# A change to a kernel

A Trainium2 kernel in raw Bass. Each change is traced through the code before it is run; then its result is given, and at the end why.

## The inputs

From the reference program:

~~~python
kernel_name = 'mk_flamingo_gated_d4_seqx_r8_a62a6b'
~~~

The reference program's inputs, by name, type and shape:

~~~text
x: float32 [32, 64, 128]
ctx_1024: float32 [32, 64, 128]
fside_BxS_0: float32 [32, 64]
mask_BxS2_bk0: bool [32, 64]
g_xattn: float32 [4]
g_ffn: float32 [4]
L0_xattn_Wk_w: float32 [128, 128]
L0_xattn_Wk_b: float32 [128]
L0_xattn_Wv_w: float32 [128, 128]
L0_xattn_Wv_b: float32 [128]
L0_ffn_router_w: float32 [8, 128]
L0_ffn_w1: float32 [8, 128, 512]
L0_ffn_w2: float32 [8, 512, 128]
L1_xattn_qn_w: float32 [128]
L1_xattn_qn_b: float32 [128]
L1_xattn_cn_w: float32 [128]
L1_xattn_cn_b: float32 [128]
L1_xattn_Wq: float32 [128, 128]
L1_xattn_bq: float32 [128]
L1_xattn_Wk: float32 [128, 128]
L1_xattn_bk: float32 [128]
L1_xattn_Wv: float32 [128, 128]
L1_xattn_bv: float32 [128]
L1_xattn_Wo: float32 [128, 128]
L1_xattn_bo: float32 [128]
L1_ffn_wg: float32 [128, 8]
L1_ffn_w1: float32 [8, 128, 512]
L1_ffn_w2: float32 [8, 512, 128]
L2_xattn_tab_g: float32 [128]
L2_xattn_tab_b: float32 [128]
L2_xattn_vid_g: float32 [128]
L2_xattn_vid_b: float32 [128]
L2_xattn_Wq: float32 [128, 768]
L2_xattn_Wk: float32 [128, 768]
L2_xattn_Wv: float32 [128, 768]
L2_xattn_q_g: float32 [768]
L2_xattn_q_b: float32 [768]
L2_xattn_k_g: float32 [768]
L2_xattn_k_b: float32 [768]
L2_xattn_Wo: float32 [768, 128]
L2_xattn_bo: float32 [128]
L2_ffn_weight: float32 [128, 128]
L3_xattn_W_gate: float32 [128, 128]
L3_xattn_b_gate: float32 [128]
L3_xattn_W_lin: float32 [256, 128]
L3_xattn_b_lin: float32 [128]
L3_ffn_ln1_scale: float32 [128]
L3_ffn_ln1_shift: float32 [128]
L3_ffn_wq: float32 [128, 128]
L3_ffn_wk: float32 [128, 128]
L3_ffn_wv: float32 [128, 128]
L3_ffn_wo: float32 [128, 128]
L3_ffn_bo: float32 [128]
L3_ffn_ln2_scale: float32 [128]
L3_ffn_ln2_shift: float32 [128]
L3_ffn_gate_w: float32 [128, 8]
L3_ffn_w1: float32 [8, 128, 256]
L3_ffn_w2: float32 [8, 128, 256]
L3_ffn_w3: float32 [8, 256, 128]
~~~

## The kernel

This version passes the check below. Parts that the changes do not touch are left out, as marked.

~~~python
from contextlib import ExitStack
import numpy as np
import concourse.bass as bass
from concourse import mybir
F32 = mybir.dt.float32
BF16 = mybir.dt.bfloat16
I32 = mybir.dt.int32
U32 = mybir.dt.uint32
U8 = mybir.dt.uint8
ALU = mybir.AluOpType
ACT = mybir.ActivationFunctionType
AX = mybir.AxisListType
P = 128
C = 128
B, SEQ = 32, 64
TOK = B * SEQ
NT = TOK // P
# ... lines 18 to 30 left out
LN_EPS = 1e-5
# ... lines 32 to 37 left out
COL = {n: i for i, n in enumerate(COLS)}
ROWV = ["bv0", "bv1", "bo1", "bo2", "b_gate", "b_lin", "bo3"]
ROW = {n: i for i, n in enumerate(ROWV)}
SQ = ["wq0", "wv0", "wq1", "wk1", "wv1", "wo1", "w_gate", "w_lin_r", "w_lin_h", "wq3", "wk3", "wv3", "wo3", "w_bitT"]
SQI = {n: i for i, n in enumerate(SQ)}
FIRST_LOADS, REST_LOADS = 7, 5
N_PHASES = 8
class Ring:
    def __init__(self, n, lag, body=2):
        self.n, self.lag, self.body = n, lag, body
    def run(self, eng, stages):
        body = self.body
        first = -(-(self.lag + 2) // body) * body
        last = self.n - self.n % body
        def step(i, par):
            for stage, lag in stages:
                t = i - lag
                if isinstance(i, int) and not 0 <= t < self.n:
                    continue
                stage(t, (par - lag) % body)
        for i in range(min(first, self.n + self.lag)):
            step(i, i % body)
        if last > first:
            with eng.Fori(first // body, last // body) as several:
                for par in range(body):
                    step(several * body + par, par)
        for i in range(max(first, last), self.n + self.lag):
            step(i, i % body)
def upto(v, most):
    return min(v, most) if isinstance(v, int) else v
def build(nc, io):
    with ExitStack() as ctx:
        def sb(name, shape, dt=F32):
            return ctx.enter_context(nc.sbuf_tensor(name, shape, dt))
# ... lines 72 to 74 left out
        def sem(name):
            if name not in sems:
                sems[name] = ctx.enter_context(nc.semaphore(name))
            return sems[name]
        x = sb("x", [P, NT, C])
        y3 = sb("y3", [P, NT, C])
        hn = sb("hn", [P, NT, C])
        ctxn = sb("ctxn", [P, NT, C])
# ... lines 83 to 94 left out
        w2 = [sb(f"w2_{n}", [P, NE * HJ * C]) for n in range(2)]
# ... lines 96 to 109 left out
        before = sb("before", [P, P])
        powm = sb("powm", [P, NT])
# ... lines 112 to 116 left out
        spare = sb("spare", [P, TOP2_BLOCKS])
        runmask = sb("runmask", [P, NE, NT])
        tokid = sb("tokid", [P, NT])
        st = sb("st", [P, NT, 6])
        st_a = sb("st_a", [P, NT])
        st_b = sb("st_b", [P, NT])
        st_c = sb("st_c", [P, NT])
        mean = sb("mean", [P, NT])
# ... lines 125 to 131 stand in the diff
        hT = two("hT", [P, P])
        cT = two("cT", [P, P])
        QT = two("QT", [P, P])
        Kb = two("Kb", [P, HPG, P])
        Vb = two("Vb", [P, GROUPS * PAIR, 4, 2, HD])
        headsum = sb("headsum", [P, 2, 2, 2, HD])
        Pr = two("Pr", [P, HEADS * SEQ])
        PT = two("PT", [P, HEADS * SEQ])
# ... lines 140 to 143 left out
        kn = [y3[:, :, :].rearrange("p t c -> p (t c)")[:, u * INNER:(u + 1) * INNER] for u in range(2)]
# ... lines 145 to 189 left out
        xb = [QT2[u % 2][:, (0, 3 * C)[u // 2]:(C, 4 * C)[u // 2]] for u in range(4)]
        xbT = [QT2[u][:, C:2 * C] for u in range(2)]
# ... lines 192 to 194 left out
        yb = [QT2[u % 2][:, (2 * C, 4 * C)[u // 2]:(3 * C, 5 * C)[u // 2]] for u in range(4)]
        hc = OT
        rows_h = nc.dram_tensor("rows_h", (TOK, C), F32).ap()
        rows_tok = nc.dram_tensor("rows_tok", (2 * TOK + ROWS, C), F32).ap()
        bank = ctx.enter_context(nc.psum_tensor("bank", [P, 8, 512], F32))
        flat = bank[:, :, :].rearrange("p b n -> p (b n)")
        block = ctx.enter_context(nc.Block())
# ... lines 202 to 205 left out
        def row(name):
            return rows[0:1, ROW[name], :]
        def tile(buf, t):
            return buf[:, bass.ds(t, 1), :].rearrange("p a c -> p (a c)")
        def at(buf, t):
            return buf[:, bass.ds(t, 1)]
        def toks(buf, t):
            return buf[:, bass.ds(t * P, P)]
# ... lines 214 to 227 stand in the diff
        MOE = ["f0", "f1", "m3"]
        ROUTE = {"f0": 0, "f1": NT, "m3": 2 * NT}
        NBLK = {"f0": TOP2_BLOCKS, "f1": TOP1_BLOCKS, "m3": TOP2_BLOCKS}
        BB = {"f0": 0, "f1": TOP2_BLOCKS, "m3": TOP2_BLOCKS + TOP1_BLOCKS}
        KTOP = {"f0": 2, "f1": 1, "m3": 2}
        SC = {"f0": 0, "f1": 2, "m3": 3}
        HT_READER = {"x2": ("q2_done", 0), }
        HT_READER.update({n: ("v_done", c) for n, c in ATT.items()})
        HT_READER.update({n: ("lg_done", c) for n, c in ROUTE.items()})
        PH = ["x0", "f0", "x1", "f1", "x2", "f2", "x3", "a3", "m3"]
        PHI = {n: i for i, n in enumerate(PH)}
        def phases():
            return PH[:N_PHASES + 1] if N_PHASES >= 8 else PH[:N_PHASES]
        def phase_start(eng, name):
            if PHI[name]:
                eng.wait_ge(sem("phase_done"), PHI[name])
            if name == "f0":
                eng.wait_ge(sem("pool_ready"), 2)
                eng.wait_ge(sem("rest_in"), 16 * REST_LOADS)
        def second_rows(name):
            return ctxn if name == "m3" else y3
# ... lines 249 to 253 left out
        xl3 = Ring(NT, 5, 4)
        bit = Ring(NT, 3)
# ... lines 256 to 274 left out
        def _(sp):
            xv = io["x"].rearrange("(t p) c -> p t c", p=P)
            for q in range(4):
                ts = slice(q * NT // 4, (q + 1) * NT // 4)
                sp.dma_start(x[:, ts, :], xv[:, ts, :]).then_inc(sem(f"x_in{q}"), 16)
# ... lines 280 to 287 left out
            sp.dma_start(ctxn[:, :, :], io["ctx"].rearrange("(t p) c -> p t c", p=P)).then_inc(sem("ctx_in"), 16)
# ... lines 289 to 296 left out
            def expert_weights(k):
# ... lines 298 to 304 left out
                for e in range(NE):
                    sp.dma_start(w2[k][:, e * n * C:(e + 1) * n * C].rearrange("p (j c) -> p j c", c=C),
# ... lines 307 to 309 left out
            for name in phases():
# ... lines 311 to 317 left out
                tiles = 4
                for q in range(NT // tiles):
                    for j in range(KTOP[name]):
                        r = slice(j * TOK + q * tiles * P, j * TOK + (q + 1) * tiles * P)
                        into = hn if j == 0 else second_rows(name)
                        sp.dma_start(into[:, q * tiles:(q + 1) * tiles, :],
                                     rows_tok[r, :].rearrange("(t p) c -> p t c", p=P)).then_inc(sem(f"gathered{q}"), 16)
                if name == "f0":
                    sp.wait_ge(sem("phase_done"), PHI[name] + 1)
                    expert_weights(2)
            sp.wait_ge(sem("phase_done"), len(phases()))
# ... lines 329 to 331 left out
        def _(pool):
            g = nc.gpsimd
            chain = [0]
            def link(ins):
                chain[0] += 1
                ins.then_inc(sem("pool_chain"), 1)
                pool.wait_ge(sem("pool_chain"), chain[0])
# ... lines 339 to 344 left out
            link(g.memset(powm[:, :], -0.5))
# ... lines 346 to 359 left out
            def later_constants():
# ... lines 361 to 372 left out
                count_up(rowid1[:, :], slot[:, 0:1], [[0, 1]], 1, 1)
                count_up(tileid[:, 0, :], slot[:, :], [[1, NT]], 0, 0)
                count_up(tileid[:, 1, :], slot[:, :], [[1, NT]], NT, 0)
                count_up(iotab[:, :], slot_src[:, :].bitcast(I32), [[1, TOP2_BLOCKS]], 0, 0)
                count_up(spare[:, :], slot_src[:, :].bitcast(I32), [[P, TOP2_BLOCKS]], 2 * TOK, 1)
                count_up(iotap[:, :], KT2[0][:, 0:P].bitcast(I32), [[1, P]], 0, 0)
                link(g.memset(runmask[:, :, :], 1.0))
                link(g.memset(runmask[:, :, 0:1], 0.0))
# ... lines 381 to 396 stand in the diff
                        after(pool, sem("v_done"), ATT[name] + t - 1)
                        g.tensor_copy(cT[u][:, :], toks(ctxT, t)).then_inc(sem("cT_ready"), 1)
                    att.run(pool, [(stage, 0)])
                    later_constants()
                if name == "x2":
                    def pow_rows(mv, rr, var, ready):
                        def stage(t, u):
                            pool.wait_ge(sem(var), t + 1)
                            g.tensor_tensor(rr[u][:, :], mv[u][:, 1:2], powm[:, 0:1], ALU.pow).then_inc(sem(ready + "_c"), 1)
# ... lines 406 to 420 left out
                    att2.run(pool, [(pow_rows(qmv, qr, "qvar", "qr_ready"), 1), (pow_rows(kmv, kr, "kvar", "kr_ready"), 1),
                                    (stage_keys, 0), (stage_values, 2), (pnorm, 3)])
                if name == "x3":
                    def keep_ctx(t, u):
                        after(pool, sem("r3_done"), t - 1)
                        g.tensor_copy(cT[u % 2][:, :], tile(ctxn, t)).then_inc(sem("cs3_ready"), 1)
                    def keep_h(t, u):
                        pool.wait_ge(sem("hs_ready"), TB[name] + t + 1)
                        g.tensor_copy(tile(y3, t), hs[u % 2][:, :]).then_inc(sem("hs_kept"), 1)
                    xl3.run(pool, [(keep_h, 0), (keep_ctx, 2)])
                if name in MOE:
# ... lines 432 to 434 left out
                    pre.run(pool, [(keep_h, 0)])
                    pool.wait_ge(sem("slots_ready"), MOE.index(name) + 1)
                    pool.wait_ge(sem("rows_stored"), 16 * (MOE.index(name) + 1))
                    nb, base = NBLK[name], BB[name]
                    ahead = 6
                    for i in range(nb + ahead):
                        if i < nb:
                            after(pool, sem("xbT1"), base + i - 3)
                            g.indirect_dma_start(xb[i % 4], None, rows_h[:, :],
                                                 bass.IndirectOffsetOnAxis(ap=slot_src[:, i:i + 1], axis=0)) \
                                .then_inc(sem(f"xb_in{i % 4}"), 16)
                        if i >= ahead:
                            b = i - ahead
# ... lines 448 to 453 stand in the diff
            act.wait_ge(sem("first_in"), 16 * FIRST_LOADS)
            a.activation(gates[:, :], gates_raw[:, :], ACT.Tanh).then_inc(sem("gates_ready"), 1)
            def evac_hT(name, region, w=None, b=None):
                def stage(t, u):
                    act.wait_ge(sem("t1_done"), TB[name] + t + 1)
                    after(act, sem(HT_READER[name][0]), HT_READER[name][1] + t - 1)
                    if w:
                        ins = a.activation(hT[u][:, :], region, ACT.Identity, bias=col(b), scale=col(w))
# ... lines 462 to 471 left out
            for name in phases():
                phase_start(act, name)
                if name in ATT:
                    base = ATT[name]
                    affine = {"x0": (None, None), "x1": ("qn_w1", "qn_b1"), "a3": ("ln1_w", "ln1_b")}[name]
                    bias_q = {"x0": "bq0", "x1": "bq1", "a3": None}[name]
# ... lines 478 to 493 left out
                    own_ctx = [(stage_ctx("cn_w1", "cn_b1", "v_done", base), 0)] if name == "x1" else []
                    att.run(act, [(evac_PT, 3), (evac_Q, 1), (expo, 2), (evac_hT(name, TO_ps, *affine), 0)] + own_ctx)
                if name == "x2":
# ... lines 497 to 502 left out
                    def scaled_rows(dst, done, gain, shift, ready):
                        def stage(t, u):
                            act.wait_ge(sem(done), t + 1)
# ... lines 506 to 511 left out
                    def norm_rows(dst, src, rr, mv, ready, done, used):
                        def stage(t, u):
                            act.wait_ge(sem(ready), t + 1)
                            after(act, sem(used), t - 1)
                            a.activation(dst[u].rearrange("p (k n) -> p k n", k=2), src, ACT.Identity,
                                         bias=mv[u][:, 0:1], scale=rr[u][:, 0:1]).then_inc(sem(done), 1)
# ... lines 518 to 531 left out
                    att2.run(act, [(scaled_rows(KT2, "ktr2", "kg", "kb", "KT2_first"), 2),
# ... lines 533 to 536 left out
                if name == "f2":
# ... lines 538 to 541 left out
                    bit.run(act, [(evac_bT, 1)])
                if name == "x3":
                    def expo(t, u):
                        act.wait_ge(sem("m3_ready"), 2 * (t + 1))
                        after(act, sem("pt3_done"), t - 1)
                        for b in range(PAIR):
                            half = slice(b * SEQ, (b + 1) * SEQ)
# ... lines 549 to 562 left out
                    def tanh_l(t, u):
                        act.wait_ge(sem("l3_done"), t + 1)
                        after(act, sem("x3_upd"), t - 1)
# ... lines 566 to 570 left out
                    xl3.run(act, [(evac_PT3, 2), (expo, 1), (evac_rT, 3), (sig, 1), (evac_h, 0), (tanh_l, 4)])
                if name in MOE:
                    affine = ("ln2_w", "ln2_b") if name == "m3" else (None, None)
                    n = MOE.index(name)
# ... lines 575 to 577 left out
                    pre.run(act, [(evac_hT(name, TO_ps, *affine), 0)] + [(evac_z, 3)] * (name == "f0"))
                    act.wait_ge(sem("gate_in"), n + 1)
                    if name == "f1":
# ... lines 581 to 589 left out
                    def evac_xbT(b, u):
                        act.wait_ge(sem("xbT1"), base + b + 1)
                        after(act, sem("h_done"), base + b - 1)
                        if name == "m3":
# ... lines 594 to 597 left out
                    def hidden(b, u):
                        act.wait_ge(sem("h_done"), base + b + 1)
                        if name == "m3":
                            after(act, sem("g3_prod"), b - 1)
                            a.activation(G[u % 2][:, 0:HID3], bank[:, u % 2, 0:HID3], ACT.Silu).then_inc(sem("g_act"), 1)
                        else:
                            after(act, sem("gtr_done"), base + b - 1)
                            fn = ACT.Gelu if name == "f0" else ACT.Relu
                            a.activation(G[u % 2][:, :], bank[:, u % 2, :], fn).then_inc(sem("g_act"), 1)
                    def evac_y(b, u):
                        act.wait_ge(sem("yps_done"), base + b + 1)
                        after(act, sem(f"yb_out{u}"), 4 * (base + b - u))
                        a.activation(yb[u], bank[:, 4 + u % 2, 0:C], ACT.Copy).then_inc(sem("yb_ready"), 1)
                    late = blocks_lag(name)
                    Ring(nb, late, 4).run(act, [(evac_xbT, 0), (hidden, 1), (evac_y, late)])
        @block.tensor
        def _(pe):
# ... lines 615 to 617 left out
            def t1(name, region):
                def stage(t, u):
# ... lines 620 to 623 left out
                    if name == "x2":
# ... lines 625 to 627 left out
            for name in phases():
                phase_start(pe, name)
                if name in ATT:
                    base = ATT[name]
                    wq, wk, wv = {"x0": ("wq0", "wv0", "wv0"), "x1": ("wq1", "wk1", "wv1"), "a3": ("wq3", "wk3", "wv3")}[name]
                    def qkv(t, u):
                        src = hT if name == "a3" else cT
                        pe.wait_ge(sem("hT_ready"), TB[name] + t + 1)
                        mm(Q_ps, sq(wq), hT[u][:, :], start=True, stop=True)
                        if name != "a3":
                            pe.wait_ge(sem("cT_ready"), base + t + 1)
                        mm(K_ps, sq(wk), src[u][:, :], start=True, stop=True)
                        for b in range(PAIR):
                            for half in range(2):
                                v_out = V_ps[half * SEQ:(half + 1) * SEQ, :].rearrange("p (m b f) -> p b m f", b=PAIR, m=GROUPS)
                                ins = mm(v_out[:, b, :, :],
                                         src[u][:, b * SEQ:(b + 1) * SEQ], sq(wv), start=True, stop=True)
                        ins.then_inc(sem("v_done"), 1)
                    def scores(g):
                        def stage(t, u):
# ... lines 648 to 651 left out
                            if name == "x1":
# ... lines 653 to 655 left out
                            if name == "a3":
# ... lines 657 to 659 left out
                            rows32 = slice(32 * g, 32 * g + 32)
                            for b in range(PAIR):
                                half = slice(b * SEQ, (b + 1) * SEQ)
                                ins = mm(S_att[half, g, :], QT[u][rows32, half], Kb[u][rows32, :, half],
                                         start=name == "x0", stop=True, skip_group_check=name != "x0")
# ... lines 665 to 678 left out
                    def values(t, u):
# ... lines 680 to 682 left out
                        for r in range(2):
                            for m in range(GROUPS):
                                f32 = slice(32 * m, 32 * m + 32)
# ... lines 686 to 688 left out
                        for b in range(PAIR):
                            for r in range(2):
                                for m in range(GROUPS):
                                    f32 = slice(32 * m, 32 * m + 32)
# ... lines 693 to 697 left out
                    def project(t, u):
                        pe.wait_ge(sem("O_ready"), base + t + 1)
                        if name == "x0":
                            nc.tensor.transpose(OY_ps, OT[u][:, :], ident[:, :]).then_inc(sem("y_done"), 1)
                            return
                        i = {"x1": 1, "a3": 3}[name]
                        mm(OY_ps, OT[u][:, :], sq(f"wo{i}"), start=True, stop=False)
                        mm(OY_ps, ones[0:1, :], row(f"bo{i}"), start=False, stop=True).then_inc(sem("y_done"), 1)
                    att.run(pe, [(qkv, 1), (values, 3), (scores(0), 1), (scores(1), 1), (transpose_P(0), 2),
                                 (t1(name, TO_ps), 0), (scores(2), 1), (transpose_P(1), 2), (transpose_P(2), 2),
                                 (scores(3), 1), (project, 3), (transpose_P(3), 2)])
                if name == "x2":
# ... lines 710 to 734 left out
                    def transpose_rows(src, ready, freed, done):
                        def stage(t, u):
                            pe.wait_ge(sem(ready), t + 1)
                            freed(t)
                            for i in range(CH2):
                                ins = nc.tensor.transpose(C2[:, i // 3, (i % 3) * P:(i % 3 + 1) * P],
                                                          src[u][:, i * P:(i + 1) * P], ident[:, :])
                            ins.then_inc(sem(done), 1)
                        return stage
                    def await_scores2(t, u):
# ... lines 745 to 747 left out
                        after(pe, sem("x2_upd"), t - 1)
                    def scores2(t, u):
                        for i in range(CH2):
                            for p in range(2):
                                for b in range(PAIR):
                                    half = slice(b * SEQ, (b + 1) * SEQ)
                                    hrow = slice(p * DH2, (p + 1) * DH2)
                                    tok = slice(i * P + b * SEQ, i * P + (b + 1) * SEQ)
# ... lines 756 to 758 left out
                    def values2(t, u):
# ... lines 760 to 763 left out
                        for i in range(CH2):
                            for p in range(2):
                                m, hf = i // 2, i % 2
                                for b in range(PAIR):
                                    krow = slice(hf * SEQ, (hf + 1) * SEQ)
# ... lines 769 to 774 left out
                    def project2(t, u):
                        pe.wait_ge(sem("OT2_ready"), t + 1)
                        pe.wait_ge(sem("sub2"), upto(t + 2, NT))
                        after(pe, sem("x2_upd"), t)
# ... lines 779 to 784 left out
                    att2.run(pe, [
# ... lines 786 to 791 left out
                if name == "f2":
# ... lines 793 to 800 left out
                    def yb_(t, u):
                        pe.wait_ge(sem("bT_ready"), t + 1)
                        after(pe, sem("xb_upd"), t)
                        mm(bank[:, 1, 0:C], bitT[u][:, :], wbit[:, :], start=True, stop=True).then_inc(sem("yb_done"), 1)
                    bit.run(pe, [(tb, 1), (yb_, 2)])
                if name == "x3":
# ... lines 807 to 828 left out
                    xl3.run(pe, [(pt3, 2), (gate_scores, 1), (r3, 3), (t1(name, TO_ps), 0), (l3, 4)])
                if name in MOE:
                    k = MOE.index(name)
# ... lines 832 to 839 left out
                    pre.run(pe, [(t1(name, TO_ps), 0)] + [(t1_ctx, 3)] * (name == "f0") + [(logits, 1)])
# ... lines 841 to 857 left out
                    def expert(b, u):
                        if name == "f1":
                            return (b - u % 2) * (nj * C // 2)
                        e = nc.tensor.value_load(blke[0:1, bass.ds(b, 1)], min_val=0, max_val=NE - 1)
                        return e * (nj * C)
# ... lines 863 to 866 left out
                    def hid(b, u):
                        off = expert(b, u) * (HID // (nj * C))
                        pe.wait_ge(sem("xbT_ready"), base + b + 1)
                        after(pe, sem("g_act"), base + b - 1)
                        if name == "m3":
# ... lines 872 to 874 left out
                    def tg(b, u):
                        src_g = G3 if name == "m3" else G
                        pe.wait_ge(sem("g3_prod" if name == "m3" else "g_act"), (0 if name == "m3" else base) + b + 1)
# ... lines 878 to 882 left out
                    def down(b, u):
# ... lines 884 to 886 left out
                        for j in range(nj):
                            ins = mm(bank[:, 4 + u % 2, 0:C], GT[u % 2][:, j * P:(j + 1) * P], w2[k][:, bass.ds(off + j * C, C)],
                                     start=j == 0, stop=j == nj - 1)
                        ins.then_inc(sem("yps_done"), 1)
                    late = blocks_lag(name)
                    Ring(nb, late, 4).run(pe, [(tblk, 0), (tg, late - 1), (hid, 1), (down, late)])
        @block.vector
        def _(dve):
            v = nc.vector
            chain = [0]
            def link(ins):
                chain[0] += 1
                ins.then_inc(sem("dve_chain"), 1)
# ... lines 900 to 953 stand in the diff
            def gf(layer):
                return gates[:, 4 + layer:5 + layer]
            def mask_rows():
                link(v.tensor_copy(maskf[:, :, :].rearrange("b t s -> b (t s)"),
                                   maskraw[:, :, :].rearrange("b t s -> b (t s)").bitcast(U8)))
                link(v.tensor_reduce(maskall[:, :], maskf[:, :, :], AX.X, ALU.min))
                link(v.tensor_tensor(maskf[:, :, 0], maskf[:, :, 0], maskall[:, :], ALU.subtract))
                link(v.tensor_scalar(maskrow[:, :, :], maskf[:, :, :], NEG, None, ALU.mult))
# ... lines 962 to 968 stand in the diff
                    dve.wait_ge(sem("gates_ready"), 1)
                if name in ATT:
                    base = ATT[name]
                    bias_k = {"x0": "bk0", "x1": "bk1", "a3": None}[name]
                    bias_v = {"x0": 0, "x1": 1, "a3": None}[name]
                    def keys(t, u):
                        dve.wait_ge(sem("QT_ready"), base + t + 1)
                        after(dve, sem("s_done"), base + t - 1)
# ... lines 977 to 980 left out
                    def vals(t, u):
                        dve.wait_ge(sem("QT_ready"), base + t + 1)
                        after(dve, sem("pv_done"), base + t - 1)
                        for half in range(2):
                            r = slice(half * SEQ, (half + 1) * SEQ)
# ... lines 986 to 999 left out
                    def subtract(t, u):
# ... lines 1001 to 1004 left out
                        v.tensor_tensor(Pr[u][:, :].rearrange("p (g h k) -> p g h k", g=GROUPS, h=HPG), s4(u), mb,
                                        ALU.subtract).then_inc(sem("sub_done"), 1)
# ... lines 1007 to 1012 left out
                    def update(t, u):
                        dve.wait_ge(sem("y_done"), base + t + 1)
                        dve.wait_ge(sem("pv_done"), base + upto(t + 2, NT))
                        if name == "a3":
                            ins = v.tensor_tensor(tile(y3, t), OY_ps, tile(y3, t), ALU.add)
                        else:
                            ins = v.scalar_tensor_tensor(tile(x, t), OY_ps, gx({"x0": 0, "x1": 1}[name]), tile(x, t),
                                                         ALU.mult, ALU.add)
                        ins.then_inc(sem("x_upd"), 1)
                    def keep_rows(t, u):
                        v.tensor_scalar(tile(y3, t), tile(x, t), at(mean, t), at(rs1, t), ALU.subtract, ALU.mult) \
                            .then_inc(sem("y3_kept"), 1)
# ... lines 1025 to 1034 stand in the diff
                    def bn_rows(ps, stt, mv, done, ready, var_sem):
                        def stage(t, u):
                            dve.wait_ge(sem(done), t + 1)
                            after(dve, sem(ready), t - 1)
                            for k in range(2):
                                v.bn_stats(stt[u][:, k, :], ps[:, k, :]).then_inc(sem(var_sem + "_c"), 1)
                            dve.wait_ge(sem(var_sem + "_c"), 4 * t + 2)
                            v.memset(aggr_gap[:, :], 0.0)
                            v.bn_aggr(mv[u][:, :], stt[u][:, :, :].rearrange("p k s -> p (k s)")) \
# ... lines 1044 to 1047 left out
                            v.tensor_scalar(mv[u][:, 1:2], mv[u][:, 1:2], LN_EPS, None, ALU.add).then_inc(sem(var_sem), 1)
                            dve.wait_ge(sem(var_sem + "_c"), 4 * t + 4)
                        return stage
                    def scaled_rows(dst, done, gain, shift, ready):
                        def stage(t, u):
                            dve.wait_ge(sem(done), t + 1)
# ... lines 1054 to 1061 left out
                    def row_max2(t, u):
# ... lines 1063 to 1068 left out
                        v.tensor_tensor(Pr[u][:, 0:INNER].rearrange("p (a i k) -> p a i k", a=2, i=CH2), s4b(), mb,
                                        ALU.subtract).then_inc(sem("sub2"), 1)
                    def sums2(t, u):
                        dve.wait_ge(sem("exp2"), t + 1)
                        v.tensor_reduce(mx[u][:, 0:H2], Pr[u][:, 0:INNER].rearrange("p (h k) -> p h k", h=H2), AX.X,
                                        ALU.add).then_inc(sem("sum2"), 1)
                        dve.wait_ge(sem("sum2"), t + 1)
                        after(dve, sem("pn2"), t - 1)
                        v.reciprocal(rinv[u][:, 0:H2], mx[u][:, 0:H2]).then_inc(sem("rinv2"), 1)
                    def update2(t, u):
                        dve.wait_ge(sem("y2_done"), t + 1)
                        v.scalar_tensor_tensor(tile(x, t), Y2_ps, gx(2), tile(x, t), ALU.mult, ALU.add) \
                            .then_inc(sem("x2_upd"), 1)
# ... lines 1082 to 1088 stand in the diff
                if name == "f2":
                    link(v.tensor_reduce(wstat[:, 0:1], sq("w_bitT"), AX.X, ALU.add, apply_absolute_value=True))
                    v.engine_nop().then_inc(sem("wabs"), 1)
                    dve.wait_ge(sem("wsum"), 1)
                    link(v.tensor_scalar(wstat[:, 1:2], bank[:, 7, 0:1], 1.0 / (C * C), BIT_EPS, ALU.mult, ALU.add))
                    link(v.reciprocal(wstat[:, 2:3], wstat[:, 1:2]))
                    link(v.tensor_scalar(wbtmp[:, :], sq("w_bitT"), wstat[:, 2:3], ROUND, ALU.mult, ALU.add))
                    link(v.tensor_scalar(wbtmp[:, :], wbtmp[:, :], ROUND, -1.0, ALU.subtract, ALU.max))
# ... lines 1097 to 1104 stand in the diff
                        v.tensor_reduce(bits[u][:, 0:1], hs[u][:, :], AX.X, ALU.max, apply_absolute_value=True).then_inc(c, 1)
                        dve.wait_ge(c, 6 * t + 1)
                        v.tensor_scalar(bits[u][:, 1:2], bits[u][:, 0:1], BIT_EPS, None, ALU.add).then_inc(c, 1)
                        dve.wait_ge(c, 6 * t + 2)
                        v.reciprocal(bits[u][:, 2:3], bits[u][:, 1:2]).then_inc(c, 1)
                        v.tensor_tensor(bits[u][:, 3:4], bits[u][:, 1:2], wstat[:, 3:4], ALU.mult).then_inc(c, 1)
                        dve.wait_ge(c, 6 * t + 4)
                        v.tensor_scalar(hs[u][:, :], hs[u][:, :], bits[u][:, 2:3], 127.0, ALU.mult, ALU.mult).then_inc(c, 1)
                        dve.wait_ge(c, 6 * t + 5)
                        v.tensor_scalar(hs[u][:, :], hs[u][:, :], 127.0, ROUND, ALU.min, ALU.add).then_inc(c, 1)
                        dve.wait_ge(c, 6 * t + 6)
                        after(dve, sem("bt_done"), t - 1)
                        v.tensor_scalar(bitq[u][:, :], hs[u][:, :], ROUND, -128.0, ALU.subtract, ALU.max) \
                            .then_inc(sem("bitq_ready"), 1)
                        dve.wait_ge(sem("bitq_ready"), t + 1)
                    def updateb(t, u):
# ... lines 1121 to 1127 stand in the diff
                    def max3(t, u):
                        dve.wait_ge(sem("s3_done"), t + 1)
                        after(dve, sem("exp3"), 2 * (t - 1))
                        for b in range(PAIR):
                            half = slice(b * SEQ, (b + 1) * SEQ)
                            v.tensor_reduce(sm3[u % 2][half, 0:1], bank[half, 1, half], AX.X, ALU.max, negate=True) \
                                .then_inc(sem("m3_ready"), 1)
                    def norm3(t, u):
# ... lines 1136 to 1139 left out
                    def update3x(t, u):
                        c = sem("x3_chain")
                        dve.wait_ge(sem("hn3"), t + 1)
                        dve.wait_ge(sem("hs_kept"), t + 1)
                        v.scalar_tensor_tensor(hn3[u % 2], hn3[u % 2], at(pw, t), tile(y3, t), ALU.mult, ALU.subtract) \
                            .then_inc(c, 1)
                        dve.wait_ge(sem("th3"), t + 1)
                        v.tensor_scalar(tile(hn, t), tile(hn, t), 0.5, 0.5, ALU.mult, ALU.add).then_inc(c, 1)
                        dve.wait_ge(c, 4 * t + 2)
                        v.tensor_tensor(tmp3[u % 2], tile(hn, t), hn3[u % 2], ALU.mult).then_inc(c, 1)
                        dve.wait_ge(c, 4 * t + 3)
                        v.tensor_tensor(tmp3[u % 2], tmp3[u % 2], tile(y3, t), ALU.add).then_inc(c, 1)
# ... lines 1152 to 1158 stand in the diff
                    k = MOE.index(name)
                    def take_logits(t, u):
# ... lines 1161 to 1167 stand in the diff
                    pre.run(dve, [(norm(name, xs, ("hn_kept", ROUTE[name])), 0)] + [(norm_ctx, 3)] * (name == "f0")
                            + [(take_logits, 2)])
                    dve.wait_ge(sem("lg_ready"), ROUTE[name] + NT)
                    def over_e(m):
                        return m.unsqueeze(2).to_broadcast([P, NT, NE])
                    def over_t(m):
                        return m.unsqueeze(1).to_broadcast([P, NT, NE])
                    def first_max(scores, best, onehot):
# ... lines 1176 to 1182 left out
                    if KTOP[name] == 2:
# ... lines 1184 to 1187 left out
                        v.tensor_tensor(wt[1][:, :], rm[1][:, :], rm[0][:, :], ALU.subtract).then_inc(sem("gate_in"), 1)
                    else:
                        link(v.tensor_copy(ohs[:, :, :], oh[0][:, :, :]))
                        v.engine_nop().then_inc(sem("oh_ready"), 1)
                        v.tensor_tensor(rt[:, :, :], lg[:, :, :], over_e(rm[0][:, :]), ALU.subtract) \
                            .then_inc(sem("gate_in"), 1)
                    gate = gf({"f0": 0, "f1": 1, "m3": 3}[name])
# ... lines 1195 to 1210 left out
                    link(v.tensor_tensor(rn[:, :, :], rscan[:, :, :], rn[:, :, :], ALU.subtract))
                    link(v.tensor_tensor(rt[:, :, :], cnt, rn[:, :, :].rearrange("p e t -> p t e"), ALU.add))
                    if KTOP[name] == 2:
# ... lines 1214 to 1217 left out
                        link(v.tensor_tensor(blk[:, 2, :], blk[:, 1, :], blk[:, 0, :], ALU.subtract))
# ... lines 1219 to 1225 left out
                    for j in range(KTOP[name]):
                        link(v.tensor_tensor(lg2[:, :, :], rt[:, :, :], oh[j][:, :, :], ALU.mult))
                        link(v.tensor_reduce(slotf[:, :], lg2[:, :, :], AX.X, ALU.add))
                        if KTOP[name] == 1:
# ... lines 1230 to 1235 left out
                            link(v.tensor_tensor(slotf[:, :], slotf[:, :], rk[:, :], ALU.subtract))
# ... lines 1237 to 1259 left out
                    link(v.tensor_scalar(g0, g0, 1.0, 0.0, ALU.subtract, ALU.max))
                    link(v.tensor_scalar(g2, g0, float(TOK), -float(TOK), ALU.is_ge, ALU.mult))
                    link(v.tensor_tensor(slot_src[:, 0:nb], g0, g2, ALU.add))
                    link(v.tensor_tensor(g0, g0, spare[:, 0:nb], ALU.subtract))
# ... lines 1264 to 1271 left out
                            .then_inc(sem("g3_prod"), 1)
                    def evac_GT(b, u):
                        dve.wait_ge(sem("gtr_done"), base + b + 1)
                        after(dve, sem("yps_done"), base + b - 1)
                        w = HID if k < 2 else HID3
                        v.tensor_copy(GT[u][:, 0:w], bank[:, 2 + u, 0:w]).then_inc(sem("GT_ready"), 1)
                    late = blocks_lag(name)
                    Ring(nb, late).run(dve, [(evac_GT, late - 1)] + [(product3, 1)] * (name == "m3"))
# ... lines 1280 to 1285 stand in the diff
                        dve.wait_ge(sem(f"gathered{q}"), 16 * (SC[name] + KTOP[name]))
                        ts = slice(q * tiles, (q + 1) * tiles)
                        for j in range(KTOP[name]):
                            rowsj = hn if j == 0 else second
                            link(v.tensor_tensor(rowsj[:, ts, :], rowsj[:, ts, :],
                                                 wt[j][:, ts].unsqueeze(2).to_broadcast([P, tiles, C]), ALU.mult))
                            link(v.tensor_tensor(x[:, ts, :], x[:, ts, :], rowsj[:, ts, :], ALU.add))
# ... lines 1293 to 1298 stand in the diff
    from concourse.bass_utils import run_bass_kernel_spmd
    a = {k: np.asarray(v) for k, v in inputs.items()}
    xi, ci = a["x"].reshape(TOK, C), a["ctx_1024"].reshape(TOK, C)
    vec = {"bq0": "L0_xattn_Wk_b", "bk0": "L0_xattn_Wv_b", "qn_w1": "L1_xattn_qn_w", "qn_b1": "L1_xattn_qn_b",
           "cn_w1": "L1_xattn_cn_w", "cn_b1": "L1_xattn_cn_b", "bq1": "L1_xattn_bq", "bk1": "L1_xattn_bk",
           "tab_g": "L2_xattn_tab_g", "tab_b": "L2_xattn_tab_b", "vid_g": "L2_xattn_vid_g", "vid_b": "L2_xattn_vid_b",
           "ln1_w": "L3_ffn_ln1_scale", "ln1_b": "L3_ffn_ln1_shift", "ln2_w": "L3_ffn_ln2_scale",
           "ln2_b": "L3_ffn_ln2_shift"}
# ... lines 1307 to 1311 left out
    square = [a["L0_xattn_Wk_w"].T, a["L0_xattn_Wv_w"].T] + [a[f"L1_xattn_{n}"].T for n in ("Wq", "Wk", "Wv", "Wo")] + [
        a["L3_xattn_W_gate"], a["L3_xattn_W_lin"][:C], a["L3_xattn_W_lin"][C:]] + [
            a[f"L3_ffn_{n}"] for n in ("wq", "wk", "wv", "wo")] + [a["L2_ffn_weight"].T]
    arrays = {
        "x": xi, "ctx": ci, "ctxT": ci.T, "cols": np.stack(columns, 1), "rows": np.stack(rowv), "wsq": np.stack(square),
# ... lines 1317 to 1329 left out
    io["out"] = nc.dram_tensor("out_dram", (TOK, C), F32, kind="ExternalOutput").ap()
    build(nc, io)
    r = run_bass_kernel_spmd(nc, [feed], core_ids=[0])
    return r.results[0]["out_dram"].reshape(B, SEQ, C)
~~~

## The check

Each version is built for the chip and then run in the instruction-level simulator with its race detector on. The run must end, and the outputs must be finite and agree with the reference within bounds. A version can fail by a data race, a semaphore race, a deadlock, NaN or inf, wrong values, a read of memory that it has not written, or a refusal by the build. The simulator fills memory that was never written with NaN and refuses most reads of bytes that still belong to an earlier tile.

## Change 1, to the kernel above

~~~diff
--- before.py
+++ after.py
@@ -125,7 +125,9 @@
         var = sb("var", [P, NT])
         veps = sb("veps", [P, NT])
         rs = sb("rs", [P, NT])
+        veps1 = sb("veps1", [P, NT])
         rs1 = sb("rs1", [P, NT])
+        st_ctx = sb("st_ctx", [P, NT, 6])
         meanc = sb("meanc", [P, NT])
         rsc = sb("rsc", [P, NT])
         hs = two("hs", [P, C])
@@ -214,14 +216,19 @@
         def after(eng, s, n):
             if not isinstance(n, int) or n > 0:
                 eng.wait_ge(s, n)
-        LNS = [("x0", False), ("f0", False), ("ctx", False), ("x1", True), ("f1", False), ("x2", True), ("f2", False),
-               ("x3", False), ("a3", True), ("m3", False)]
-        POW = {}
+        TWICE = ("x1", "x2", "a3")
+        EARLY = 3 * NT // 4
+        STATS = ["x0", "f0", "x1", "f1", "x2", "f2", "x3", "a3", "m3"]
+        TILES_OF = {"all": slice(0, NT), "early": slice(0, EARLY), "late": slice(EARLY, NT)}
+        VARS, POWS = {}, {}
         n = 0
-        for name, twice in LNS:
-            POW[name] = n
-            n += 2 if twice else 1
-        LNI = {name: i for i, (name, _) in enumerate(LNS)}
+        for name in STATS:
+            for part in ["all"] if name == "x0" else ["early", "late"]:
+                n += 2 if name == "a3" else 1
+                VARS[name, part], POWS[name, part] = len(VARS) + 1, n
+            if name == "f0":
+                n += 1
+                VARS["ctx", "all"], POWS["ctx", "all"] = len(VARS) + 1, n
         LOOPS = ["x0", "f0", "x1", "f1", "x2", "x3", "a3", "m3"]
         TB = {name: NT * i for i, name in enumerate(LOOPS)}
         ATT = {"x0": 0, "x1": NT, "a3": 2 * NT}
@@ -381,16 +388,18 @@
                 for u in range(2):
                     link(g.memset(P3[u][:, :], 0.0))
                 g.engine_nop().then_inc(sem("pool_ready"), 1)
-            def powers(name, count):
-                for k in range(count):
-                    pool.wait_ge(sem("var_ready"), POW[name] + k + 1)
-                    g.tensor_tensor((rsc if name == "ctx" else rs)[:, :], veps[:, :], powm[:, :], ALU.pow) \
-                        .then_inc(sem("rstd_ready"), 1)
+            def powers(name, part):
+                ts = TILES_OF[part]
+                pool.wait_ge(sem("var_ready"), VARS[name, part])
+                g.tensor_tensor((rsc if name == "ctx" else rs)[:, ts], veps[:, ts], powm[:, ts], ALU.pow) \
+                    .then_inc(sem("rstd_ready"), 1)
+                if name == "a3":
+                    g.tensor_tensor(rs1[:, ts], veps1[:, ts], powm[:, ts], ALU.pow).then_inc(sem("rstd_ready"), 1)
             for name in phases():
                 phase_start(pool, name)
-                powers(name, 2 if dict(LNS)[name] else 1)
+                powers(name, "all" if name == "x0" else "late")
                 if name == "f0":
-                    powers("ctx", 1)
+                    powers("ctx", "all")
                 if name == "x0":
                     pool.wait_ge(sem("ctxT_in"), 16)
                     def stage(t, u):
@@ -448,6 +457,8 @@
                             pool.wait_ge(sem("yb_ready"), base + b + 1)
                             g.indirect_dma_start(rows_tok[:, :], bass.IndirectOffsetOnAxis(ap=slot_dst[:, b:b + 1], axis=0),
                                                  yb[b % 4], None).then_inc(sem(f"yb_out{b % 4}"), 16)
+                if name != phases()[-1]:
+                    powers(PH[PHI[name] + 1], "early")
         @block.scalar
         def _(act):
             a = nc.scalar
@@ -900,54 +911,55 @@
                 dve.wait_ge(sem("dve_chain"), chain[0])
             def tile_stats(src, t):
                 v.bn_stats(tile(st, t), tile(src, t)).then_inc(sem("bn_done"), 1)
-            def next_stats(src, updated, base=0):
+            def next_stats(name, src, updated, base=0):
+                done = []
                 def stage(t, u):
                     dve.wait_ge(sem(updated), base + t + 1)
                     tile_stats(src, t)
+                    if isinstance(t, int) and t >= EARLY and not done and name != phases()[-1]:
+                        done.append(t)
+                        row_scales(PH[PHI[name] + 1], "early")
                 return stage
-            def stats(name, src, meanwhile=None):
-                i, twice = LNI[name], dict(LNS)[name]
-                mn = meanc if name == "ctx" else mean
-                if name == "x0":
-                    for q in range(4):
-                        dve.wait_ge(sem(f"x_in{q}"), 16)
-                        for t in range(q * NT // 4, (q + 1) * NT // 4):
-                            tile_stats(src, t)
+            parts = [0]
+            def row_scales(name, part):
+                ts = TILES_OF[part]
+                mn, sums = (meanc, st_ctx) if name == "ctx" else (mean, st)
                 if name == "ctx":
-                    dve.wait_ge(sem("ctx_in"), 16)
-                    with dve.Fori(0, NT // 4) as t4:
-                        for k in range(4):
-                            tile_stats(src, t4 * 4 + k)
-                dve.wait_ge(sem("bn_done"), (i + 1) * NT)
-                v.tensor_tensor(st_a[:, :], st[:, :, 1], st[:, :, 4], ALU.add).then_inc(sem("st_parts"), 1)
-                v.tensor_tensor(st_b[:, :], st[:, :, 1], st[:, :, 4], ALU.subtract).then_inc(sem("st_parts"), 1)
-                v.tensor_tensor(st_c[:, :], st[:, :, 2], st[:, :, 5], ALU.add).then_inc(sem("st_parts"), 1)
-                dve.wait_ge(sem("st_parts"), 3 * (i + 1))
-                link(v.tensor_scalar(mn[:, :], st_a[:, :], 0.5, None, ALU.mult))
-                link(v.scalar_tensor_tensor(st_b[:, :], st_b[:, :], 0.25, st_b[:, :], ALU.mult, ALU.mult))
-                link(v.scalar_tensor_tensor(var[:, :], st_c[:, :], 1.0 / C, st_b[:, :], ALU.mult, ALU.add))
-                if name == "ctx":
-                    dve.wait_ge(sem("rstd_ready"), POW["f0"] + 1)
-                v.tensor_scalar(veps[:, :], var[:, :], LN_EPS, None, ALU.add).then_inc(sem("var_ready"), 1)
-                if name == "ctx":
-                    return
-                if meanwhile:
-                    meanwhile()
-                dve.wait_ge(sem("rstd_ready"), POW[name] + 1)
-                if twice:
-                    link(v.tensor_copy(rs1[:, :], rs[:, :]))
-                    link(v.tensor_tensor(st_a[:, :], var[:, :], rs1[:, :], ALU.mult))
-                    link(v.tensor_tensor(st_b[:, :], st_a[:, :], rs1[:, :], ALU.mult))
-                    v.tensor_scalar(veps[:, :], st_b[:, :], LN_EPS, None, ALU.add).then_inc(sem("var_ready"), 1)
-                    dve.wait_ge(sem("rstd_ready"), POW[name] + 2)
-                    link(v.tensor_tensor(rs[:, :], rs[:, :], rs1[:, :], ALU.mult))
+                    dve.wait_ge(sem("ctx_summed"), NT)
+                    dve.wait_ge(sem("rstd_ready"), POWS["f0", "late"])
+                else:
+                    dve.wait_ge(sem("bn_done"), NT * STATS.index(name) + ts.stop)
+                parts[0] += 3
+                v.tensor_tensor(st_a[:, ts], sums[:, ts, 1], sums[:, ts, 4], ALU.add).then_inc(sem("st_parts"), 1)
+                v.tensor_tensor(st_b[:, ts], sums[:, ts, 1], sums[:, ts, 4], ALU.subtract).then_inc(sem("st_parts"), 1)
+                v.tensor_tensor(st_c[:, ts], sums[:, ts, 2], sums[:, ts, 5], ALU.add).then_inc(sem("st_parts"), 1)
+                dve.wait_ge(sem("st_parts"), parts[0])
+                link(v.tensor_scalar(mn[:, ts], st_a[:, ts], 0.5, None, ALU.mult))
+                link(v.scalar_tensor_tensor(st_b[:, ts], st_b[:, ts], 0.25, st_b[:, ts], ALU.mult, ALU.mult))
+                link(v.scalar_tensor_tensor(var[:, ts], st_c[:, ts], 1.0 / C, st_b[:, ts], ALU.mult, ALU.add))
+                if name in TWICE:
+                    link(v.tensor_scalar(veps1[:, ts], var[:, ts], LN_EPS, None, ALU.add))
+                    v.scalar_tensor_tensor(veps[:, ts], veps1[:, ts], LN_EPS, var[:, ts], ALU.mult, ALU.add) \
+                        .then_inc(sem("var_ready"), 1)
+                else:
+                    v.tensor_scalar(veps[:, ts], var[:, ts], LN_EPS, None, ALU.add).then_inc(sem("var_ready"), 1)
+            def await_scales(name, t):
+                part = "all" if name == "x0" else "early" if isinstance(t, int) and t < EARLY else "late"
+                dve.wait_ge(sem("rstd_ready"), POWS[name, part])
+            def late_scales(name, t):
+                if name != "x0" and isinstance(t, int) and t == 0:
+                    row_scales(name, "late")
+                    if name == "f0":
+                        row_scales("ctx", "all")
             def norm(name, xs, also=None):
                 def stage(t, u):
+                    await_scales(name, t)
                     after(dve, sem("t1_done"), TB[name] + t - 1)
                     if also:
                         after(dve, sem(also[0]), also[1] + t - 1)
                     v.tensor_scalar(hs[u % 2][:, :], tile(xs, t), at(mean, t), at(rs, t), ALU.subtract, ALU.mult) \
                         .then_inc(sem("hs_ready"), 1)
+                    late_scales(name, t)
                 return stage
             def gx(layer):
                 return gates[:, layer:layer + 1]
@@ -962,7 +974,12 @@
             for name in phases():
                 phase_start(dve, name)
                 xs = y3 if name == "m3" else x
-                stats(name, xs, {"f0": lambda: stats("ctx", ctxn), "x1": mask_rows}.get(name))
+                if name == "x0":
+                    for q in range(4):
+                        dve.wait_ge(sem(f"x_in{q}"), 16)
+                        for t in range(q * NT // 4, (q + 1) * NT // 4):
+                            tile_stats(x, t)
+                    row_scales(name, "all")
                 if name == "x0":
                     dve.wait_ge(sem("pool_ready"), 1)
                     dve.wait_ge(sem("first_in"), 16 * FIRST_LOADS)
@@ -1025,10 +1042,14 @@
                     def update3(t, u):
                         dve.wait_ge(sem("y3_kept"), t + 1)
                         update(t, u)
+                    def ctx_stats(t, u):
+                        dve.wait_ge(sem("ctx_in"), 16)
+                        v.bn_stats(tile(st_ctx, t), tile(ctxn, t)).then_inc(sem("ctx_summed"), 1)
                     a3 = name == "a3"
                     att.run(dve, [(row_max, 2), (norm(name, xs), 0), (subtract, 2), (keys, 1), (vals, 1)]
                             + [(keep_rows, 0)] * a3 + [(update3 if a3 else update, 4), (normalise, 3),
-                                                       (next_stats(y3 if a3 else x, "x_upd", base), 4)])
+                                                       (next_stats(name, y3 if a3 else x, "x_upd", base), 4)]
+                            + [(ctx_stats, 4)] * (name == "x0"))
                     dve.wait_ge(sem("x_upd"), base + NT)
                     v.engine_nop().then_inc(sem("phase_done"), 1)
                 if name == "x2":
@@ -1082,7 +1103,7 @@
                     att2.run(dve, [(update2, 5), (bn_rows(A2, qst, qmv, "q2_done", "qn_ready", "qvar"), 1),
                                    (bn_rows(B2, kst, kmv, "k2_done", "kn_ready", "kvar"), 1),
                                    (scaled_rows(KT2, "ktr2", "kg", "kb", "KT2_second"), 2), (row_max2, 3),
-                                   (norm(name, xs), 0), (next_stats(x, "x2_upd"), 5), (sums2, 3),
+                                   (norm(name, xs), 0), (next_stats(name, x, "x2_upd"), 5), (sums2, 3),
                                    (scaled_rows(QT2, "qtr2", "qg", "qb", "QT2_second"), 1)])
                     dve.wait_ge(sem("x2_upd"), NT)
                     v.engine_nop().then_inc(sem("phase_done"), 1)
@@ -1097,8 +1118,10 @@
                     v.tensor_scalar(wbit[:, :], wbtmp[:, :], 1.0, None, ALU.min).then_inc(sem("wbit_ready"), 1)
                     link(v.scalar_tensor_tensor(wstat[:, 3:4], wstat[:, 1:2], 1.0 / 127.0, gf(2), ALU.mult, ALU.mult))
                     def normb(t, u):
+                        await_scales(name, t)
                         v.tensor_scalar(hs[u][:, :], tile(x, t), at(mean, t), at(rs, t), ALU.subtract, ALU.mult) \
                             .then_inc(sem("bit_rows"), 1)
+                        late_scales(name, t)
                     def quant(t, u):
                         c = sem("bit_chain")
                         dve.wait_ge(sem("bit_rows"), t + 1)
@@ -1121,7 +1144,7 @@
                         dve.wait_ge(sem("yb_done"), t + 1)
                         v.scalar_tensor_tensor(tile(x, t), bank[:, 1, 0:C], bits[u][:, 3:4], tile(x, t), ALU.mult,
                                                ALU.add).then_inc(sem("xb_upd"), 1)
-                    bit.run(dve, [(normb, 0), (updateb, 3), (quant, 1), (next_stats(x, "xb_upd"), 3)])
+                    bit.run(dve, [(normb, 0), (updateb, 3), (quant, 1), (next_stats(name, x, "xb_upd"), 3)])
                     dve.wait_ge(sem("xb_upd"), NT)
                     v.engine_nop().then_inc(sem("phase_done"), 1)
                 if name == "x3":
@@ -1152,7 +1175,7 @@
                         dve.wait_ge(c, 4 * t + 4)
                         v.scalar_tensor_tensor(tile(x, t), tmp3[u % 2], gx(3), tile(x, t), ALU.mult, ALU.add) \
                             .then_inc(sem("x3_upd"), 1)
-                    xl3.run(dve, [(norm(name, xs, ("hs_kept", 0)), 0), (max3, 1), (update3x, 5), (norm3, 1), (next_stats(x, "x3_upd"), 5)])
+                    xl3.run(dve, [(norm(name, xs, ("hs_kept", 0)), 0), (max3, 1), (update3x, 5), (norm3, 1), (next_stats(name, x, "x3_upd"), 5)])
                     dve.wait_ge(sem("x3_upd"), NT)
                     v.engine_nop().then_inc(sem("phase_done"), 1)
                 if name in MOE:
@@ -1161,7 +1184,7 @@
                         dve.wait_ge(sem("lg_done"), ROUTE[name] + t + 1)
                         v.tensor_copy(tile(lg, t), L_ps).then_inc(sem("lg_ready"), 1)
                     def norm_ctx(t, u):
-                        dve.wait_ge(sem("rstd_ready"), POW["ctx"] + 1)
+                        dve.wait_ge(sem("rstd_ready"), POWS["ctx", "all"])
                         after(dve, sem("tc_done"), t - 1)
                         v.tensor_scalar(hc[u][:, :], tile(ctxn, t), at(meanc, t), at(rsc, t), ALU.subtract, ALU.mult) \
                             .then_inc(sem("hc_ready"), 1)
@@ -1280,6 +1303,8 @@
                     if name == "m3":
                         dve.wait_ge(sem("t1_done"), TB[name] + NT)
                         link(v.scalar_tensor_tensor(x[:, :, :], y3[:, :, :], gate, x[:, :, :], ALU.mult, ALU.add))
+                    if name == "f0":
+                        mask_rows()
                     second = second_rows(name)
                     tiles = 4
                     for q in range(NT // tiles):
@@ -1293,6 +1318,8 @@
                         if name != "m3":
                             for t in range(q * tiles, (q + 1) * tiles):
                                 tile_stats(x, t)
+                            if (q + 1) * tiles == EARLY and name != phases()[-1]:
+                                row_scales(PH[PHI[name] + 1], "early")
                     v.engine_nop().then_inc(sem("phase_done"), 1)
 def kernel(**inputs):
     import concourse.bacc as bacc
~~~

### Trace

1. The hunks in diff order.
- SBUF gains `veps1` [P,16] and `st_ctx` [P,16,6], that is 64 and 384 bytes per partition.
- `LNS`/`POW`/`LNI` become `STATS`, `TILES_OF`, `VARS`, `POWS`, with `EARLY = 12`.
- Pool `powers` works on column slices and, for `a3`, also writes `rs1`. The late part runs at phase start, and the next phase's early part at phase end.
- DVE `stats` becomes `row_scales`, `await_scales` and `late_scales`; `next_stats` triggers the early part.
- The phase head computes `x0` statistics alone.
- `ctx_stats` (lag 4, semaphore `ctx_summed`) joins the `x0` ring.
- The x2, f2 and x3 rings pass `name`; `normb` gains the waits.
- `norm_ctx` waits on `POWS["ctx","all"]`.
- `mask_rows` moves from the head of x1 to the f0 tail, and MOE tails call `row_scales` after q = 2.

2. Count tables. The loop gives VARS: x0 1, f0 early 2, f0 late 3, ctx 4, x1 5 and 6, f1 7 and 8, x2 9 and 10, f2 11 and 12, x3 13 and 14, a3 15 and 16, m3 17 and 18. POWS is the same through x3, then a3 16 and 18, m3 19 and 20. DVE emits x0, f0 early (x0 tail), f0 late and ctx (at f0's t = 0), x1 early (f0 tail), and so on, which is the same order. Pool emits `powers("x0","all")`, f0 early at the end of x0, then f0 late and ctx at the start of f0, again the same order. For a3 each Pool call increments `rstd_ready` twice and POWS names the second. Only Pool increments `rstd_ready` and only DVE increments `var_ready`, so each threshold has one meaning.

3. Does the early part get emitted exactly once? It needs an integer t >= 12.
- `Ring.run` with n = 16 and body 2 leaves i = 16 upward in the epilogue. Lag 4 gives t = 12 at i = 16.
- Lag 5 (x2) gives t = 12 at i = 17.
- `bit` (lag 3) has t = 13 at i = 16.
- `xl3`, body 4, has `first` = 8 and `last` = 16; lag 5 gives t = 12 at i = 17.
- No prologue t reaches 12. `done` stops a second call. `att`'s own definition is left out, but its stages go to lag 4, so its epilogue must reach i = 19.
- MOE phases: (q+1)*4 == 12 at q = 2, once.

4. `bn_done`. In x0, 16 statistics come from the load, and 13 more exist when t = 12 has been issued. f0 early waits for 16*1+12 = 28, which 29 covers. f0 late waits for 32, all issued in x0. x1 early waits for 32+12 = 44: after q = 2 of f0, 12 are added to 32. The ctx statistics no longer count here: they use `ctx_summed`, and the index of x1 in `STATS` is 2 without ctx. m3 early waits for 16*8+12 = 140; a3 has added 13 to 128. All are met by earlier instructions of the same queue, so no cycle arises.

5. `st_parts` and `link` are build-time counters. Could they be emitted inside a Fori body? `late_scales` demands an integer t == 0, which is i = 0; `next_stats` demands an integer t; the MOE loop is plain Python. So each call is emitted once, in program order, and `parts[0]` grows by three as three increments follow.

6. Waits for the scales. In the first trips norm takes integer t < 12 and waits for the early value; at t = 0 it then emits the late calculation. A middle trip in the Fori has a symbolic t and waits for the late value, which is already satisfied on every further trip. The last norm tile, t = 15, lies in that Fori. Late columns are therefore never read before Pool's late pow.

7. Is there a deadlock between Pool and DVE? At f0: Pool passes `phase_start`, then waits for `var_ready` 3. DVE runs norm t = 0 (needs `rstd_ready` 2, given at the end of x0 by Pool), emits f0 late (3), then the ctx call waits for `ctx_summed` 16 and `rstd_ready` 3. Pool gives 3 without any further DVE action, then waits for `var_ready` 4, which DVE gives. `norm_ctx` waits for 4. In other phases Pool's early call ends the phase, and it needs only the DVE tail, which does not wait on that call. DVE's `phase_done` comes after its early call without needing Pool's answer. Closed.

8. Overwrite of `veps`. ctx writes all 16 columns: early columns were read by pow 2, awaited at t = 0, and late ones by pow 3, awaited in `row_scales`. x1 early writes columns 0..11 after `norm_ctx` waited for pow 4. Elsewhere early columns are rewritten at a phase tail after t = 0 awaited their pow; late columns are rewritten at the next phase's t = 0 after the Fori awaited theirs. `veps1` is read by Pool only for a3: early columns are written in x3, late ones at a3's t = 0, and nothing writes it afterwards.

9. Overwrite of `mean` and `rs`. At an x0 tail, columns 0..11 of `mean` are rewritten while the ring still runs. Printed readers are norm, in f2 `normb` and, in a3, `keep_rows`, all at lag 0, all issued before i = 16, all on DVE. The Trainium skill gives VectorE a strict FIFO queue, so the `st_parts` wait in `row_scales`, on sums issued behind those reads, covers them before `mean` is rewritten, and the chain of completed `link` instructions lies between those reads and the `var_ready` that lets Pool write `rs`. In a3 the `keep_rows` at t = 0 follows norm in the list, and `late_scales` touches only columns 12..15. `rs1` is not written for m3.

10. Read after write on DVE. The skill warns that the pipeline drain does not make a same-engine dependent read safe. In `row_scales` the three sums are awaited by `st_parts`; `mn`, `st_b`, `var`, `veps1` all go through `link`, so the `veps` instruction reads finished data. `mean` is linked before any norm. `st` is covered by `bn_done`, `st_ctx` by `ctx_summed`.

11. Formula for double normalising. The old product is (var+e)^-0.5 times (var/(var+e)+e)^-0.5, which is (var + e(var+e))^-0.5. The new line gives `veps1*LN_EPS + var`, the same quantity. The old `rs1` equals `veps1^-0.5`, now made by Pool for a3, whose printed `keep_rows` is its reader. Other readers among left-out lines cannot be checked.

12. `ctx_stats`. It reads `ctxn` after `ctx_in` 16; SP issues that load. All 16 tiles are written in `st_ctx` through lag 4, before f0's first read. Its bn_stats operands have the old tile shapes, so they are legal. The Pool pow slices are SBUF to SBUF with two tensor inputs, as GPSIMD may take.

13. `mask_rows` in f0. `maskraw` must be loaded: f0's `phase_start` waits for every `rest_in` load, and the old site in x1 had no later load wait. The result precedes f0's `phase_done`, so x1 readers see it. Do `maskf` or `maskrow` share bytes with buffers that ACT or Pool still use at the f0 tail? Their declarations are left out; nothing printed shows such sharing.

14. Other overlaps. `pw`'s declaration is left out; were it to share a statistics column, the late write would precede its use and the early write would follow update3x of tiles 0..11. Space growth is 448 bytes per partition, and the total cannot be formed.

15. Weighing: all counters, slices and cross-engine waits agree. The riskiest new access is Pool's write of `rs[:, 0:12]` during the previous phase's tail, closed by `pool.wait_ge(sem("var_ready"), VARS[name, part])` behind the DVE reads. The remaining doubt is the unseen mask buffers. The forecast is a pass.

Verdict before the run: it passes the check (chance of passing: 80 in 100).

### Result

The version passed the check.

## Why change 1 passed

A near version deadlocked:

~~~text
DeadlockException: Deadlock detected!
simulate(): machine quiescent with 13 timeline(s) still parked — deadlock:
  Core 0: DVE waits for PL, PL waits for DVE.
  The program has branches, so an instruction said to be still to come may never run.
  Core 0: DVE is stuck at I-8833 (EventSemaphore, just before kernel.py:933): hn_kept (Sem110) is 0 and must be >= 1. PL I-318 (TensorCopy, kernel.py:443) would add 1, but comes 2 instructions after I-314, where PL is stuck; 23 more instructions would add to it.
[cut]
~~~

From that version to this one:

~~~diff
--- before.py
+++ after.py
@@ -945,18 +945,20 @@
                     v.tensor_scalar(veps[:, ts], var[:, ts], LN_EPS, None, ALU.add).then_inc(sem("var_ready"), 1)
             def await_scales(name, t):
-                if name != "x0" and isinstance(t, int) and t == 2:
+                part = "all" if name == "x0" else "early" if isinstance(t, int) and t < EARLY else "late"
+                dve.wait_ge(sem("rstd_ready"), POWS[name, part])
+            def late_scales(name, t):
+                if name != "x0" and isinstance(t, int) and t == 0:
                     row_scales(name, "late")
                     if name == "f0":
                         row_scales("ctx", "all")
-                part = "all" if name == "x0" else "early" if isinstance(t, int) and t < EARLY else "late"
-                dve.wait_ge(sem("rstd_ready"), POWS[name, part])
             def norm(name, xs, also=None):
                 def stage(t, u):
+                    await_scales(name, t)
                     after(dve, sem("t1_done"), TB[name] + t - 1)
                     if also:
                         after(dve, sem(also[0]), also[1] + t - 1)
-                    await_scales(name, t)
                     v.tensor_scalar(hs[u % 2][:, :], tile(xs, t), at(mean, t), at(rs, t), ALU.subtract, ALU.mult) \
                         .then_inc(sem("hs_ready"), 1)
+                    late_scales(name, t)
                 return stage
             def gx(layer):
@@ -1120,4 +1122,5 @@
                         v.tensor_scalar(hs[u][:, :], tile(x, t), at(mean, t), at(rs, t), ALU.subtract, ALU.mult) \
                             .then_inc(sem("bit_rows"), 1)
+                        late_scales(name, t)
                     def quant(t, u):
                         c = sem("bit_chain")
~~~

The riskiest point is the order of two waits across Pool and DVE. At phase start Pool runs `powers(name, "late")`, which blocks on `pool.wait_ge(sem("var_ready"), VARS[name, part])`. Its `pre.run(pool, [(keep_h, 0)])` comes afterwards on the same queue. DVE must therefore publish the late variance before any DVE wait that needs `keep_h`.

The near version called `row_scales(name, "late")` at t = 2, after `after(dve, sem(also[0]), also[1] + t - 1)`. In f0, `ROUTE` is 0, so at t = 2 that wait asks for `hn_kept` >= 0 + 2 - 1 = 1. This is the wait in the message. Pool's TensorCopy I-318 would supply the 1, but lies two instructions behind I-314. I-314 is likely the late pow waiting for `var_ready` 3: the ctx pow and the copy are the two instructions that follow. Each engine waited for the other.

Here `late_scales` runs after the norm of t = 0. There the target is -1, so `after` emits no wait; at t = 1 it is 0, again none. For f0 the norm of t = 0 needs from Pool only the early pow, which Pool issued in the previous phase. So `var_ready` 3 and 4 are published before the first `hn_kept` wait. The rule comes from the code's queue order, and the message confirms the cycle.

The trace in hindsight. Step 7 decided it: it followed f0 through `var_ready` 3 and 4 and saw that the late variance is issued at t = 0. It did not name the edge that bites, Pool's `keep_h` queued behind `powers(name, "late")` with DVE's `hn_kept` wait from t = 2. For other phases it discussed only the early call. Step 15 put the greatest risk on `rs[:, 0:12]`, not on this order. Steps 3, 11, 13 and 14 had doubts resting on left-out lines (`att`, `rs1` readers, the mask buffers, `pw`). The pass shows none of them breaks the checked run; it settles nothing about the chip.

To carry over. When a calculation that another engine waits for at its phase start is moved into a loop trip, check that it is issued before the first trip whose wait needs work queued behind that engine's wait.
